# A change to a kernel

A Trainium2 kernel in Tile. Each change is traced through the code before it is run; then its result is given, and at the end why.

## The inputs

From the reference program:

~~~python
kernel_name = 'mk_gnn_resnorm_d2_gnn_r16_d9120f'
def setup_inputs(seed: int=0):
    np.random.seed(seed)
    _w = jnp.asarray
    def _rec_inputs():
        import jax
        import jax.numpy as jnp
        _gk = jax.random.key(seed)
        x = -0.0003713 + 1 * jax.random.normal(jax.random.fold_in(_gk, 1), (6250, 256), jnp.float32)
        src = jax.random.randint(jax.random.fold_in(_gk, 2), (100000,), 0, 6250, jnp.int32)
        dst = jnp.minimum((6250 * jax.random.uniform(jax.random.fold_in(_gk, 3), (100000,)) ** 2.0).astype(jnp.int32), 99999)
        _o = jnp.argsort(dst, stable=True)
        src = src[_o]
        dst = dst[_o]
        edge_type_8 = jax.random.randint(jax.random.fold_in(_gk, 12), (100000,), 0, 8, jnp.int32)
        return (x, src, dst, edge_type_8)
    x, src, dst, edge_type_8 = _rec_inputs()
    def _L0_gnn_setup():
        import jax, jax.numpy as jnp
        import numpy as np
        N, E, D, R, L = (3125, 15625, 256, 8, 3)
        key = jax.random.key(seed)
        k = jax.random.split(key, 7)
        scale = 1.0 / np.sqrt(D)
        x = jax.random.normal(k[0], (N, D), dtype=jnp.float32)
        edge_index = jax.random.randint(k[1], (2, E), 0, N, dtype=jnp.int64)
        edge_type = jax.random.randint(k[2], (E,), 0, R, dtype=jnp.int64)
        W_rel = jax.random.normal(k[3], (L, R, D, D), dtype=jnp.float32) * scale
        W_root = jax.random.normal(k[4], (L, D, D), dtype=jnp.float32) * scale
        bias = jax.random.normal(k[5], (L, D), dtype=jnp.float32) * 0.02
        return {'x': x, 'edge_index': edge_index, 'edge_type': edge_type, 'W_rel': W_rel, 'W_root': W_root, 'bias': bias}
    _L0_gnn_all = _L0_gnn_setup()
    _L0_gnn_in = {k: v for k, v in _L0_gnn_all.items() if k in ('W_rel', 'W_root', 'bias')}
    del _L0_gnn_all
    def _L1_gnn_setup():
        import jax, jax.numpy as jnp
        import numpy as np
        N, IN_CH, HEADS, OUT_CH, E = (3125, 256, 4, 64, 50000)
        key = jax.random.key(seed)
        k1, k2, k3, k4, k5 = jax.random.split(key, 5)
        x = jax.random.normal(k1, (N, IN_CH), dtype=jnp.float32)
        edge_index = jax.random.randint(k2, (2, E), 0, N, dtype=jnp.int64)
        bw = float(np.sqrt(6.0 / (IN_CH + HEADS * OUT_CH)))
        ba = float(np.sqrt(6.0 / (HEADS + OUT_CH)))
        weight = jax.random.uniform(k3, (IN_CH, HEADS * OUT_CH), jnp.float32, -bw, bw)
        attn_l = jax.random.uniform(k4, (HEADS, OUT_CH), jnp.float32, -ba, ba)
        attn_r = jax.random.uniform(k5, (HEADS, OUT_CH), jnp.float32, -ba, ba)
        return {'x': x, 'edge_index': edge_index, 'weight': weight, 'attn_l': attn_l, 'attn_r': attn_r}
    _L1_gnn_all = _L1_gnn_setup()
    _L1_gnn_in = {k: v for k, v in _L1_gnn_all.items() if k in ('weight', 'attn_l', 'attn_r')}
    del _L1_gnn_all
    return {'x': x, 'src': src, 'dst': dst, 'edge_type_8': edge_type_8, 'L0_gnn_W_rel': _L0_gnn_in['W_rel'], 'L0_gnn_W_root': _L0_gnn_in['W_root'], 'L0_gnn_bias': _L0_gnn_in['bias'], 'L1_gnn_weight': _L1_gnn_in['weight'], 'L1_gnn_attn_l': _L1_gnn_in['attn_l'], 'L1_gnn_attn_r': _L1_gnn_in['attn_r']}
~~~

## The kernel

This version passes the check below. Parts that the changes do not touch are left out, as marked.

~~~python
import math
from contextlib import ExitStack
import concourse.bass as bass
import concourse.tile as tile
from concourse import bass_isa, mybir
from concourse.bass import ds
from concourse.masks import make_identity
from concourse._compat import with_exitstack
F32 = mybir.dt.float32
I32 = mybir.dt.int32
BF16 = mybir.dt.bfloat16
AF = mybir.ActivationFunctionType
ALU = mybir.AluOpType
AX = mybir.AxisListType
PSUM = bass.MemoryType.PSUM
DRAM = bass.MemoryType.DRAM
DVE = mybir.EngineType.DVE
P = 128
EPS = 1e-5
GT = 4
# ... lines 21 to 35 stand in the diff
LEAD = 6
GWIN = 256
# ... lines 38 to 44 stand in the diff
        self.CH = (self.T + P - 1) // P
        self.W = []
        for c in range(self.CH * P // WB):
            f = min(1.0, (c + 1) * WB * P / E)
            step = 2.0 * N * f / E
# ... lines 50 to 61 stand in the diff
        return self.reach(range(self.TH, tm)) & self.reach(range(tm, self.T))
    def order(self):
        g = [list(range(k, min(k + GT, self.T))) for k in range(self.TH, self.T, GT)][::-1]
        a = [[t for t in k if t >= self.TM] for k in g if k[-1] >= self.TM]
        b = [[t for t in k if t < self.TM] for k in g if k[0] < self.TM]
        n = max(1, len(b) - LEAD)
        seq, k = [], 0
        for i, g in enumerate(b):
            while k < len(a) and k * n <= i * len(a):
                seq.append((0, a[k]))
                k += 1
            seq.append((1, g))
        return seq + [(0, g) for g in a[k:]]
    def hot_high(self, t):
        return self.N * ((P * (t + 1) + NEAR) / self.E) ** 2
    def hot_low(self, t):
        return self.N * (max(0, P * t - NEAR) / self.E) ** 2 - 1.0
    def hot_tiles(self, n):
        return [t for t in range(self.TH)
                if self.hot_low(t) - 0.01 <= n <= self.hot_high(t) + 0.01]
    def high(self, t):
        return max(self.N * ((P * (t + 1) + MARGIN) / self.E) ** 2, 127.0)
    def low(self, t):
        return self.N * (max(0.0, P * t - MARGIN) / self.E) ** 2 - 1.0
# ... lines 86 to 99 left out
    bias: bass.AP,
    weight: bass.AP,
    attn_l: bass.AP,
    attn_r: bass.AP,
    out: bass.AP,
):
    nc = tc.nc
    N, D = x.shape
    E = src.shape[0]
# ... lines 109 to 115 stand in the diff
    const = ctx.enter_context(tc.tile_pool(name="const", bufs=1))
    dram = ctx.enter_context(tc.tile_pool(name="dram", bufs=1, space=DRAM))
    xs = [x] + [dram.tile([N, D], F32, name=f"x{l}") for l in range(1, L)]
    xb = [None] + [dram.tile([N, 3 * D // 2], F32, name=f"xb{l}") for l in range(1, L)]
    flag = const.tile([1, 1], I32, name="flag")
    fast(tc, const, pl, x, xs, xb, src, dst, edge_type, w_rel, w_root, bias, weight,
         attn_l, attn_r, out, flag)
    bad = nc.values_load(flag[0:1, 0:1], min_val=0, max_val=6 * T + P)
    with tc.If(bad > 0):
        general(tc, x, src, dst, edge_type, w_rel, w_root, bias, weight, attn_l, attn_r, out)
def fast(tc, const, pl, x, xs, xb, src, dst, edge_type, w_rel, w_root, bias, weight,
         attn_l, attn_r, out, flag):
    nc = tc.nc
    N, D = x.shape
    E = src.shape[0]
    L, R = w_rel.shape[0], w_rel.shape[1]
    H, DH = attn_l.shape
    KC = D // P
    NT, T, CH, WMAX = pl.NT, pl.T, pl.CH, pl.WMAX
    KR = KC * R
    with ExitStack() as top:
        tab = top.enter_context(tc.tile_pool(name="tab", bufs=1))
        ident = tab.tile([P, P], F32, name="ident")
        idx = tab.tile([P, CH * P], I32, name="idx")
        key = tab.tile([P, CH * P], F32, name="key")
        pos = tab.tile([1, CH * P], I32, name="pos")
        iota_p = tab.tile([P, 1], F32, name="iota_p")
        eps = tab.tile([P, 1], F32, name="eps")
        bias_b = tab.tile([P, L, D], F32, name="bias_b")
        w1x = tab.tile([P, KC, D + 2 * H], F32, name="w1x")
        altab = tab.tile([P, NT, H], F32, name="altab")
        al3 = tab.tile([P, 3, NT, H], BF16, name="al3")
        ga = tab.tile([P, NT, H], F32, name="ga")
# ... lines 149 to 155 stand in the diff
        hl = tab.tile([P, pl.TH], F32, name="hl")
        dram = top.enter_context(tc.tile_pool(name="lanes", bufs=1, space=DRAM))
        lane = dram.tile([NT * P], I32, name="lane")
        with tc.tile_pool(name="ps_p", bufs=2, space=PSUM) as ps_p:
            tables(tc, pl, ps_p, src, dst, edge_type, ident, idx, key, pos, iota, iota_p,
                   lane, hk, hl, hif, dt, flag, R, H)
        y = dram.tile([NT * P, D], F32, name="y")
        with ExitStack() as s:
            wp = s.enter_context(tc.tile_pool(name="wp", bufs=1))
            sp = s.enter_context(tc.tile_pool(name="sp", bufs=1))
            xp = s.enter_context(tc.tile_pool(name="xp", bufs=3))
            ps_w = s.enter_context(tc.tile_pool(name="ps_w", bufs=4, space=PSUM))
            ps_d = s.enter_context(tc.tile_pool(name="ps_d", bufs=2, space=PSUM))
            ps_t = s.enter_context(tc.tile_pool(name="ps_t", bufs=1, space=PSUM))
            S = [sp.tile([P, KR, n * P + PAD], F32, name=f"S{f}") for f, n in enumerate(NS)]
            hold = {j: sp.tile([P, D], F32, name=f"hold{j}") for j in sorted(pl.shared(pl.TM))}
            nc.vector.memset(eps, EPS)
            for t in S:
                nc.scalar.memzero(t)
            nc.sync.dma_start(bias_b, bias.rearrange("l d -> (l d)").partition_broadcast(P))
            with tc.tile_pool(name="fold", bufs=2) as fp:
                fold_weights(tc, fp, w1x, weight, attn_l, attn_r)
            def load_w(l):
                q = nc.sync if l else nc.scalar
                wr = wp.tile([P, KC, R, D], F32, name="wr")
                wo = wp.tile([P, KC, D], F32, name="wo")
                for k in range(KC):
                    q.dma_start(
# ... lines 184 to 194 stand in the diff
                    with ExitStack() as u:
# ... lines 196 to 203 stand in the diff
        with tc.manual_schedule():
            attention(tc, pl, opn, A, al3, ga, hif, dt, yT0, iota, ident, eps, w1x, altab, y, out, H)
def tables(tc, pl, ps_t, src, dst, edge_type, ident, idx, key, pos, iota, iota_p, lane, hk, hl,
           hif, dt, flag, R, H):
    nc = tc.nc
    E, NT, T, CH, WMAX = pl.E, pl.NT, pl.T, pl.CH, pl.WMAX
    TF = E // P
    with tc.tile_pool(name="prep", bufs=1) as prep:
        make_identity(nc, ident)
        row = prep.tile([P, iota.shape[1]], F32, name="row")
        nc.gpsimd.iota(row, pattern=[[1, iota.shape[1]]], base=0, channel_multiplier=0,
                       allow_small_or_imprecise_dtypes=True)
        nc.gpsimd.iota(iota_p, pattern=[[0, 1]], base=0, channel_multiplier=1,
                       allow_small_or_imprecise_dtypes=True)
        tn = prep.tile([P, CH], F32, name="tn")
        nc.gpsimd.iota(tn, pattern=[[P, CH]], base=0, channel_multiplier=1,
                       allow_small_or_imprecise_dtypes=True)
        nc.scalar.copy(iota, row)
        raw, flt = [], []
        for i, (a, eng) in enumerate(((src, nc.sync), (dst, nc.scalar), (edge_type, nc.sync))):
# ... lines 224 to 229 left out
            if TF < T:
                eng.dma_start(r[n:n + 1, CH - 1], a[E - P:E].unsqueeze(0))
# ... lines 232 to 236 left out
            raw.append(r)
            flt.append(prep.tile([P, CH, P], F32, name=f"flt{i}"))
        sf, df, tf = flt
        parts = [(max(0, CH - 2), CH)]
        while parts[-1][0]:
            parts.append((max(0, parts[-1][0] - 4), parts[-1][0]))
        def turned(o, f, c0, c1):
            pt = ps_t.tile([P, 4 * P], F32, name="pt")
            for c in range(c0, c1):
                nc.tensor.transpose(pt[:, (c - c0) * P:(c - c0 + 1) * P], f[:, c], ident)
            nc.vector.tensor_copy(o[:, c0 * P:c1 * P], pt[:, :(c1 - c0) * P])
        for c0, c1 in parts:
            nc.vector.tensor_copy(sf[:, c0:c1], raw[0][:, c0:c1])
            turned(idx, sf, c0, c1)
        wm = prep.tile([P, CH], F32, name="wm")
        for b, w in enumerate(pl.W):
# ... lines 253 to 256 left out
        lim = float(pl.N) / float(E) ** 2
# ... lines 258 to 261 left out
        nc.vector.tensor_tensor(most, most, wm, ALU.subtract)
# ... lines 263 to 272 left out
        at = prep.tile([P, CH], F32, name="at")
# ... lines 274 to 279 left out
        def place(o, c0, c1):
            m0, m1 = pl.TM // P, (pl.TM + P - 1) // P
# ... lines 282 to 285 left out
            if m0 < m1 and c0 <= m0 < c1:
# ... lines 287 to 289 left out
                nc.vector.tensor_scalar(m, tn[:, m0:m1], float(pl.TM) - 0.5, None, op0=ALU.is_gt)
                nc.vector.tensor_tensor(up, up, o[:, m0:m1], ALU.subtract)
                nc.vector.scalar_tensor_tensor(o[:, m0:m1], up, m, o[:, m0:m1],
                                               op0=ALU.mult, op1=ALU.add)
        for c0, c1 in parts:
            nc.vector.tensor_copy(df[:, c0:c1], raw[1][:, c0:c1])
            nc.scalar.copy(tf[:, c0:c1], raw[2][:, c0:c1])
            nc.vector.tensor_reduce(lo[:, c0:c1], df[:, c0:c1], AX.X, ALU.min)
            nc.vector.tensor_tensor(
                sf[:, c0:c1], df[:, c0:c1],
                lo[:, c0:c1].unsqueeze(2).to_broadcast([P, c1 - c0, P]), ALU.subtract)
# ... lines 301 to 303 left out
            turned(key, sf, c0, c1)
# ... lines 305 to 308 left out
            for c in range(c0, c1):
                nc.tensor.matmul(pr[0:1, (c - c0) * P:(c - c0 + 1) * P], posf[:, c:c + 1], ident,
                                 start=True, stop=True)
            nc.vector.tensor_copy(pos[0:1, c0 * P:c1 * P], pr[0:1, :(c1 - c0) * P])
        ht = prep.tile([P, P], F32, name="ht")
        hi_i = prep.tile([P, pl.TH], I32, name="hi_i")
        nc.vector.scalar_tensor_tensor(ht, df[:, 0], 512.0, tf[:, 0], op0=ALU.mult, op1=ALU.add)
        ph = ps_t.tile([P, 4 * P], F32, name="pt")
        nc.tensor.transpose(ph[:, :P], ht, ident)
        nc.tensor.transpose(ph[:, P:2 * P], df[:, 0], ident)
        nc.vector.tensor_copy(dt, ph[:, P:P + NT])
        hn_i = prep.tile([P, NT], I32, name="hn_i")
        nc.vector.tensor_scalar(hn_i, idx[:, :NT], 7, None, op0=ALU.arith_shift_right)
        nc.vector.tensor_copy(hif, hn_i)
        nc.vector.tensor_scalar(hi_i, idx[:, :pl.TH], 7, None, op0=ALU.arith_shift_right)
        nc.vector.tensor_copy(hl, hi_i)
        nc.vector.scalar_tensor_tensor(hk, hl, float(R), ph[:, :pl.TH], op0=ALU.mult, op1=ALU.add)
        nc.vector.tensor_scalar(hi_i, idx[:, :pl.TH], P - 1, None, op0=ALU.bitwise_and)
        nc.vector.tensor_copy(hl, hi_i)
        if TF < T:
            nc.vector.memset(key[:P - (E - TF * P), T - 1:T], -1.0)
# ... lines 330 to 336 left out
        nc.vector.tensor_tensor(a, hi, lo, ALU.subtract)
# ... lines 338 to 356 left out
        nc.vector.tensor_scalar(b, tn, float(pl.TH) - 0.5, None, op0=ALU.is_lt)
# ... lines 358 to 368 left out
def fold_weights(tc, mp, w1x, weight, attn_l, attn_r):
    nc = tc.nc
    D = weight.shape[0]
    H, DH = attn_l.shape
    KC = D // P
    nc.sync.dma_start(w1x[:, :, :D], weight.rearrange("(k p) e -> p k e", p=P))
    for i, a in enumerate((attn_r, attn_l)):
        t = mp.tile([P, GT, D], F32, name="msg")
        ab, pr = t[:, 0], t[:, 1:1 + KC]
        nc.sync.dma_start(ab, a.rearrange("h d -> (h d)").partition_broadcast(P))
        nc.vector.tensor_tensor(pr, w1x[:, :, :D], ab.unsqueeze(1).to_broadcast([P, KC, D]),
                                ALU.mult)
# ... lines 381 to 387 stand in the diff
    KC = D // P
    R = wr.shape[2]
    NT = pl.NT
    LAST = N - (NT - 1) * P
    NG = len(groups)
    table = xs[l]
    done = ([], [])
    late = {j for f, j in ready if f == 0}
    def rows(j):
        return P if j < NT - 1 else LAST
    def onehot(i):
        g = groups[i][1]
        w = R * pl.W[g[0] // WB]
        oh = op.tile([P, GT, R * pl.WMAX], BF16 if l else F32, name="oh")
        nc.vector.tensor_tensor(
            oh[:, :len(g), :w], iota[:, :w].unsqueeze(1).to_broadcast([P, len(g), w]),
            key[:, g[0]:g[-1] + 1].unsqueeze(2).to_broadcast([P, len(g), w]), ALU.is_equal)
        return oh
    def places(i):
        f, g = groups[i]
        _, v = nc.values_load_multi_w_load_instructions(
            pos[0:1, g[0]:g[-1] + 1], engines=[DVE], min_val=0, max_val=NS[f] * P - 1,
            skip_runtime_bounds_check_because="a remainder of the ring's size")
        return v
    def gather(i):
        g = groups[i][1]
        msg = mp.tile([P, GT, 3 * D // 2 if l else D], F32, name="msg")
        for q, t in enumerate(g):
            nc.gpsimd.indirect_dma_start(
                out=msg[:, q, :], out_offset=None, in_=xb[l] if l else table,
                in_offset=bass.IndirectOffsetOnAxis(ap=idx[:, t:t + 1], axis=0))
        return msg
    def windows(i, msg, oh):
        g = groups[i][1]
        w = R * pl.W[g[0] // WB]
# ... lines 423 to 425 left out
        for n, (q, t) in enumerate(reversed(list(enumerate(g)))):
# ... lines 427 to 429 left out
            for k in range(KC):
                if l == 0:
                    nc.tensor.matmul(pw[:, k * w:(k + 1) * w], msg[:, q, k * P:(k + 1) * P],
                                     oh[:, q, :w], start=True, stop=True)
                    continue
# ... lines 435 to 439 left out
            res.append((q, t, pw))
        return res
    def add(i, wins, vals):
        f, g = groups[i]
        n = NS[f]
        W = pl.W[g[0] // WB]
        for q, t, pw in wins:
            a, b = pl.touched(t)
            o = S[f][:, :, ds(vals[q], W)]
            ins = nc.vector.tensor_tensor(
                o, o, pw.rearrange("p (a b) -> p a b", b=W), ALU.add)
            for j in done[f][-n:]:
                assert j > b
                if all((j - m) % n for m in range(a, b + 1)):
                    tc.declare_no_dep(ins.ins, group=f"used{l}_{f}_{j}",
                                      reason="the window lies in other node tiles of the ring")
            for h, j in ready:
                assert (h != f or j <= b or j in done[f]
                        or j % n not in [m % n for m in range(a, b + 1)])
    def load_rows(j):
        n = rows(j)
        t = xp.tile([P, D], F32, name="xin", bufs=3)
# ... lines 462 to 465 left out
    xres = {}
    def load_residual(j):
        n = rows(j)
        t = xres[j] = xp.tile([P, D], F32, name="xres", bufs=2)
# ... lines 470 to 472 left out
    def turn(t, xT=None):
        pt = ps_t.tile([P, 4 * P], F32, name="pt")
        for k in range(KC):
            nc.tensor.transpose(pt[:, k * P:(k + 1) * P], t[:, k * P:(k + 1) * P], ident)
        if xT is None:
            xT = xp.tile([P, KC, P], F32, name="xT", bufs=4)
        nc.scalar.copy(xT.rearrange("p k n -> p (k n)"), pt[:, :D])
        return xT
    def fold(f, j):
        n = NS[f]
        if j % n == 0 and j:
            nc.vector.tensor_tensor(S[f][:, :, :PAD], S[f][:, :, :PAD], S[f][:, :, n * P:],
                                    ALU.add)
            nc.vector.memset(S[f][:, :, n * P:], 0.0)
    def cols(f, j):
        at = (j % NS[f]) * P
        return S[f][:, :, at:at + P]
    def dense(f, j, xT):
        pd = ps_d.tile([P, 512], F32, name="pd")
        s = cols(f, j)
        for k in range(KC if xT is not None else 0):
            nc.tensor.matmul(pd[:, :D], xT[:, k], wo[:, k], start=(k == 0), stop=False)
            yield
        for k in range(KC):
            for r in range(R):
                i = nc.tensor.matmul(pd[:, :D], s[:, k * R + r], wr[:, k, r],
                                     start=(xT is None and k == r == 0), stop=(k == KC - 1 and r == R - 1))
                tc.add_to_no_dep_group(f"used{l}_{f}_{j}", i.ins)
                if k < KC - 1 or r < R - 1:
                    yield
        done[f].append(j)
        fin.append((f, j, pd))
# ... lines 505 to 510 stand in the diff
            nc.vector.tensor_copy(hold[j], pd[:, :D])
            return
        if j in hold:
            nc.vector.tensor_tensor(pd[:, :D], pd[:, :D], hold[j], ALU.add)
        nc.vector.tensor_tensor(pd[:, :D], pd[:, :D], bias_b[:, l], ALU.add)
        if not final:
            h = xp.tile([P, D], F32, name="h", bufs=2)
            nc.scalar.activation(h, pd[:, :D], AF.Relu)
# ... lines 519 to 531 stand in the diff
        st = xp.tile([P, 6], F32, name="st")
        mv = xp.tile([P, 2], F32, name="mv")
        rs = xp.tile([P, 1], F32, name="rs")
        nc.vector.bn_stats(st, z)
        nc.vector.bn_aggr(mv, st)
        nc.scalar.activation(rs, mv[:, 1:2], AF.Sqrt, bias=eps)
        nc.vector.reciprocal(rs, rs)
        yt = xp.tile([P, 3 * D // 2], F32, name="yt", bufs=2)[:, :D]
        nc.vector.tensor_scalar(yt, z, mv[:, 0:1], rs, op0=ALU.subtract, op1=ALU.mult)
        nc.sync.dma_start(y[j * P:(j + 1) * P, :], yt)
        return yt
    def logits(j, yt):
        if j == 0:
            turn(yt, yT0)
            return
        if prepared:
            opn.append(j)
        yT = turn(yt)
        pt = ps_t.tile([P, 4 * P], F32, name="pt")
        for k in range(KC):
            nc.tensor.matmul(pt[:, :H], yT[:, k], w1x[:, k, D + H:D + 2 * H],
                             start=(k == 0), stop=(k == KC - 1))
# ... lines 554 to 561 stand in the diff
                if t not in lows:
                    lows[t] = hp.tile([P, P], BF16, name="low", bufs=LOWS)
                    nc.vector.tensor_scalar(lows[t], iota[:, :P], hl[:, t:t + 1], None,
                                            op0=ALU.is_equal)
                    gone = list(lows)[:-LOWS]
                    assert not any(u in gone for _, u in pairs[m:] + [k[:2] for k in made])
                oh = hp.tile([P, NT * R], BF16, name="sel", bufs=SELS)
                nc.vector.tensor_scalar(oh, iota[:, :NT * R], float(512 * n), hk[:, t:t + 1],
                                        op0=ALU.add, op1=ALU.is_equal)
                made.append((n, t, oh))
            if m >= SELS - 2:
                n, t, oh = made.pop(0)
                tiles = pl.hot_tiles(n)
                if t == tiles[0]:
                    pc = ps_d.tile([P, 512], F32, name="pd")
                nc.tensor.matmul(pc[:, :NT * R], lows[t], oh, start=(t == tiles[0]),
                                 stop=(t == tiles[-1]))
                if t == tiles[-1]:
                    nc.scalar.copy(A[:, :, n * R:(n + 1) * R],
                                   pc[:, :NT * R].rearrange("p (j r) -> p j r", r=R))
                    nc.vector.tensor_reduce(top[:, n:n + 1], pc[:, :NT * R], AX.X, ALU.max)
            yield
        most = hp.tile([P, 2], F32, name="most")
        nc.vector.tensor_reduce(most[:, 0:1], top, AX.X, ALU.max)
        nc.vector.tensor_scalar(most[:, 0:1], most[:, 0:1], 256.5, None, op0=ALU.is_gt)
        nc.vector.memset(most[:, 1:2], 1.0)
        pt = ps_t.tile([P, 4 * P], F32, name="pt")
        nc.tensor.matmul(pt[0:1, 0:1], most[:, 0:1], most[:, 1:2], start=True, stop=True)
        nc.vector.tensor_copy(most[0:1, 0:1], flag)
        nc.vector.tensor_tensor(most[0:1, 0:1], most[0:1, 0:1], pt[0:1, 0:1], ALU.add)
        nc.vector.tensor_copy(flag, most[0:1, 0:1])
        yield
    def products():
        B = GT
        loads = [range(a, min(a + B, NT)) for a in range(0, NT, B)]
        def load(js):
            t = mp.tile([P, GT, 3 * D // 2 if l else D], F32, name="msg")[:, :, :D]
            full = len(js) if js[-1] < NT - 1 or LAST == P else len(js) - 1
            if full < len(js):
                nc.vector.memset(t[:, full], 0.0)
                nc.sync.dma_start(t[:LAST, full], table[(js[0] + full) * P:N, :])
            if full:
# ... lines 604 to 620 stand in the diff
                    nc.sync.dma_start(x3[:LAST, full], xb[l][(js[0] + full) * P:N, :])
                if full:
                    nc.sync.dma_start(x3[:, :full], xb[l][js[0] * P:(js[0] + full) * P, :].rearrange(
                        "(t p) d -> p t d", p=P))
                yield
# ... lines 626 to 640 stand in the diff
                                         stop=(j == js[-1] and c == 2))
            yield
            if m == 0:
                nc.vector.tensor_copy(sums, ph[:, :HH * D])
            else:
                nc.vector.tensor_tensor(sums, sums, ph[:, :HH * D], ALU.add)
        pt = ps_t.tile([P, 4 * P], F32, name="pt")
        for h in range(HH):
            for k in range(KC):
                nc.tensor.transpose(pt[:, (h * KC + k) * P:(h * KC + k + 1) * P],
                                    sums[:, h * D + k * P:h * D + (k + 1) * P], ident)
        for k in range(KC):
            for h in range(HH):
                o = cols(1, 0)[:, k * R:(k + 1) * R, h * HN:(h + 1) * HN]
                q = (h * KC + k) * P
                nc.vector.tensor_tensor(
                    o, o, pt[:, q:q + P].rearrange("p (n r) -> p r n", r=R), ALU.add)
        yield
    al3, ga, hif, yT0, lane, dst, iota_p = att
    prepared, opn = [], [0]
    def prepare():
        low, high = halves(A)
        prepared.append(True)
        split3(nc, xp, al3.rearrange("p c j h -> p c (j h)"), altab.rearrange("p j h -> p (j h)"))
# ... lines 665 to 667 left out
        for m in range(len(parts) + 2):
            todo = []
            if 0 <= m - 1 < len(parts):
                js = parts[m - 1]
                e = slice(js[0] * P, (js[-1] + 1) * P)
                t = ints.pop(m - 1)
                for k, o in enumerate((low, high)):
                    nc.vector.tensor_scalar(o[:, e], t[:, k * B * P:k * B * P + len(js) * P],
                                            iota_p, None, op0=ALU.is_equal)
            if m < len(parts):
                js = parts[m]
                t = hp.tile([P, GT, D], F32, name="ints")
                ints[m] = t.rearrange("p a d -> p (a d)").bitcast(I32)
                e = slice(js[0] * P, (js[-1] + 1) * P)
                for k, a in enumerate((lane, dst)):
                    nc.sync.dma_start(ints[m][:, k * B * P:k * B * P + len(js) * P],
                                      a[e].partition_broadcast(P))
            if m >= 2:
                js = parts[m - 2]
                t = hp.tile([P, GT, D], F32, name="picks").rearrange("p a d -> p (a d)")
                mask = t[:, :len(js) * NT].rearrange("p (a b) -> p a b", b=NT)
                nc.vector.tensor_tensor(
                    mask, iota[:, :NT].unsqueeze(1).to_broadcast([P, len(js), NT]),
                    hif[:, js[0]:js[-1] + 1].unsqueeze(2).to_broadcast([P, len(js), NT]),
                    ALU.is_equal)
                for j0 in range(js[0], js[-1] + 1, 2):
# ... lines 694 to 702 left out
                    todo.append((j0, n, pb))
            yield
# ... lines 705 to 712 left out
            yield
    last = {}
    for (f, j), i in ready.items():
        if f == 0 or j not in late:
            last[j] = (i, f)
    fetch = {}
    for j, (i, f) in last.items():
        fetch.setdefault(max(0, i - 5), []).append(j)
    early = {}
    for j, (i, f) in last.items():
        early.setdefault(max(0, i - 2), []).append(j)
# ... lines 724 to 730 stand in the diff
        nc.vector.memset(altab, 0.0)
    for i in range(NG + 5):
# ... lines 733 to 739 stand in the diff
        for j in sorted(fetch.get(i, []), reverse=True):
            held[j] = load_rows(j)
        if i < NG:
            msg = gather(i)
            vals = places(i)
        if i + AHEAD < NG:
            ohs.append(onehot(i + AHEAD))
        for j, yt in [t for k, t in log if k <= i - 2]:
            logits(j, yt)
        log = [(k, t) for k, t in log if k > i - 2]
        for f, j, pd in fin:
            yt = finish(f, j, pd)
            clear(f, j)
            if yt is not None:
                log.append((i, (j, yt)))
# ... lines 755 to 760 stand in the diff
                turned.pop(0)
                break
# ... lines 763 to 768 stand in the diff
            xTs[j] = turn(held.pop(j))
        for f, j in sorted((k for k, r in ready.items() if r == i), key=lambda k: -k[1]):
            fold(f, j)
            kept = f == 1 and j in late
# ... lines 773 to 779 stand in the diff
    st = pool.tile([P, n, 6], F32, name=f"st_{tag}")
    mv = pool.tile([P, n, 2], F32, name=f"mv_{tag}")
    rs = pool.tile([P, n], F32, name=f"rs_{tag}")
    for t in range(n):
        nc.vector.bn_stats(st[:, t], z[:, t])
        nc.vector.bn_aggr(mv[:, t], st[:, t])
    nc.scalar.activation(rs, mv[:, :, 1], AF.Sqrt, bias=eps)
    nc.vector.reciprocal(rs, rs)
    for t in range(n):
        nc.vector.tensor_scalar(o[:, t], z[:, t], mv[:, t, 0:1], rs[:, t:t + 1],
                                op0=ALU.subtract, op1=ALU.mult)
def store(nc, out, o, j0, g):
    N = out.shape[0]
    NT = (N + P - 1) // P
    last = N - (NT - 1) * P
# ... lines 795 to 798 left out
    if full < g:
        nc.sync.dma_start(out[(j0 + full) * P:N, :], o[:last, full])
def softmax(nc, a, s, m, g, H):
    nc.vector.scalar_tensor_tensor(a, s, 0.01, s, op0=ALU.mult, op1=ALU.max)
    nc.vector.tensor_reduce(m, a, AX.X, ALU.max)
    nc.vector.tensor_tensor(a, a, m.unsqueeze(2).to_broadcast([P, g, H]), ALU.subtract)
# ... lines 805 to 808 left out
def halves(A):
    v = A.rearrange("p j s -> p (j s)")
    n = v.shape[1] // 2
    return v[:, :n], v[:, n:]
def split3(nc, pool, o, v):
    r = pool.tile(list(v.shape), F32, name="rest", bufs=1)
    nc.vector.tensor_copy(o[:, 0], v)
    nc.vector.tensor_tensor(r, v, o[:, 0], ALU.subtract)
    nc.vector.tensor_copy(o[:, 1], r)
    nc.vector.tensor_tensor(r, r, o[:, 1], ALU.subtract)
    nc.vector.tensor_copy(o[:, 2], r)
def attention(tc, pl, opn, A, al3, ga, hif, dt, yT0, iota, ident, eps, w1x, altab, y, out, H):
    nc = tc.nc
    NT = pl.NT
    D = y.shape[1]
    KC = D // P
    DH = D // H
    NL = len(opn)
    HD = H * DB
    assert HD == P
    G = min(7, 512 // ((NL + 1) * 3 * H))
    with ExitStack() as s:
        q1 = s.enter_context(tc.tile_pool(name="q1", bufs=1))
        q2 = s.enter_context(tc.tile_pool(name="q2", bufs=2))
# ... lines 833 to 836 left out
        low, high = halves(A)
        parts = [range(a, min(a + G, NT)) for a in range(0, NT, G)]
        parts = parts[1:-1] + parts[:1] + parts[-1:]
        def rows_of(js):
# ... lines 841 to 844 left out
        ygs = {c: rows_of(parts[c]) for c in range(3)}
        ohd = q1.tile([P, NT, DB], F32, name="ohd")
        nc.vector.tensor_tensor(ohd, iota[:, :DB].unsqueeze(1).to_broadcast([P, NT, DB]),
                                dt.unsqueeze(2).to_broadcast([P, NT, DB]), ALU.is_equal)
        mask = q1.tile([P, NT, NL], F32, name="mask")
        for n, j in enumerate(opn):
# ... lines 851 to 854 left out
        for k in range(KC):
            nc.scalar.copy(
# ... lines 857 to 863 left out
        assert opn[0] == 0
        for n, j in enumerate(opn[1:]):
# ... lines 866 to 877 left out
        nc.scalar.copy(xt, pz[:, :DH])
# ... lines 879 to 882 left out
        for js in parts:
            g, e = len(js), slice(js[0], js[-1] + 1)
            pg = ps_1.tile([P, 512], F32, name="p1")
            for u, t in enumerate(js):
# ... lines 887 to 907 left out
        for c, js in enumerate(parts):
# ... lines 909 to 912 left out
        def weighted(js):
            g = len(js)
            bt = q2.tile([P, G, P], F32, name="bt")
            for u0 in range(0, g, 4):
                n = min(4, g - u0)
                pb = ps_2.tile([P, 512], F32, name="p2")
                for u in range(n):
                    nc.tensor.transpose(pb[:, u * P:(u + 1) * P],
                                        bn[:, js[0] + u0 + u].rearrange("p h d -> p (h d)"), ident)
                nc.scalar.copy(bt[:, u0:u0 + n].rearrange("p n q -> p (n q)"), pb[:, :n * P])
# ... lines 923 to 963 left out
        pos = {0: weighted(parts[0])}
        prev = None
        for c in range(n + 1):
            if c + 1 < n:
                pos[c + 1] = weighted(parts[c + 1])
            if c < n:
                z = summed(parts[c], pos.pop(c), ygs.pop(c))
                if c + 3 < n:
                    ygs[c + 3] = rows_of(parts[c + 3])
# ... lines 973 to 980 left out
def general(tc, x, src, dst, edge_type, w_rel, w_root, bias, weight, attn_l, attn_r, out):
    nc = tc.nc
    N, D = x.shape
    E = src.shape[0]
    L, R = w_rel.shape[0], w_rel.shape[1]
    H, DH = attn_l.shape
    KC = D // P
    NT = (N + P - 1) // P
    NP = NT * P
    EB = P * GK
    NB = (E + EB - 1) // EB
    NFB = E // EB
    TP = (E - NFB * EB) // GK
    assert TP * GK == E - NFB * EB
    LAST = N - (NT - 1) * P
    AW = NP + GWIN
    TW = D + H
    CW = GCW
    with ExitStack() as ctx:
        const = ctx.enter_context(tc.tile_pool(name="gconst", bufs=1))
        dram = ctx.enter_context(tc.tile_pool(name="gdram", bufs=1, space=DRAM))
        ident = const.tile([P, P], F32, name="gident")
        make_identity(nc, ident)
        iota = const.tile([P, GWIN], F32, name="giota")
        nc.gpsimd.iota(iota, pattern=[[1, GWIN]], base=0, channel_multiplier=0,
# ... lines 1006 to 1008 left out
        bias_sb = const.tile([P, L, KC], F32, name="gbias")
        with nc.allow_non_contiguous_dma("768 biases"):
            nc.scalar.dma_start(bias_sb, bias.rearrange("l (k p) -> p l k", p=P))
        xr = dram.tile([N * R, D], F32, name="xr")
        tab = dram.tile([N, TW], F32, name="gtab")
        tab_l = dram.tile([N, H], F32, name="gtab_l")
# ... lines 1015 to 1017 left out
        def load_x(t, c0, nt):
            full = nt if c0 + nt < NT or LAST == P else nt - 1
            if full < nt:
                nc.vector.memset(t[:, full, :], 0.0)
                nc.sync.dma_start(t[:LAST, full, :], x[(c0 + full) * P:N, :])
# ... lines 1023 to 1026 left out
        with ExitStack() as s:
            idxp = s.enter_context(tc.tile_pool(name="gidxp", bufs=1))
            wp = s.enter_context(tc.tile_pool(name="gw", bufs=1))
            p2 = s.enter_context(tc.tile_pool(name="gp2", bufs=2))
            ps_t = s.enter_context(tc.tile_pool(name="gps_t", bufs=2, space=PSUM))
            ps_m = s.enter_context(tc.tile_pool(name="gps_m", bufs=3, space=PSUM))
            ps_w = s.enter_context(tc.tile_pool(name="gps_w", bufs=2, space=PSUM))
            idx = idxp.tile([P, NB, GK], I32, name="gidx_t")
# ... lines 1035 to 1044 left out
            with tc.tile_pool(name="gprep", bufs=1) as prep:
                ty = prep.tile([P, NB, GK], I32, name="gty")
                dsti = prep.tile([P, NB, GK], I32, name="gdsti")
                load_edges(idx, src, 0)
                load_edges(ty, edge_type, 0)
                load_edges(dsti, dst, -1)
                nc.vector.tensor_scalar(idx, idx, float(R), None, op0=ALU.mult)
                nc.vector.tensor_tensor(idx, idx, ty, ALU.add)
# ... lines 1053 to 1066 left out
                nc.vector.tensor_tensor(
                    rel, rel, mx[:, 0].unsqueeze(2).to_broadcast([P, NB, GK]), ALU.subtract)
                nc.vector.tensor_copy(lo_i, mx[:, 0])
                nc.vector.tensor_tensor(mm[:, 0], mx[:, 1], mx[:, 0], ALU.subtract)
# ... lines 1071 to 1074 left out
            def dense(l, wr, wo):
                for c in range((NP + CW - 1) // CW):
# ... lines 1077 to 1080 left out
                    if l == 0:
                        xin = p2.tile([P, CW // P, D], F32, name="gxin")
                        load_x(xin, n0 // P, nt)
                        for t in range(nt):
                            pt = ps_t.tile([P, KC, P], F32, name="gpt")
                            for k in range(KC):
                                nc.tensor.transpose(pt[:, k], xin[:, t, k * P:(k + 1) * P], ident)
                            nc.vector.tensor_copy(xT[:, :, t * P:(t + 1) * P], pt)
                    else:
                        for k in range(KC):
                            nc.scalar.activation(xT[:, k, :cw], agg[:, k, n0:n0 + cw], AF.Relu,
                                                 bias=bias_sb[:, l - 1, k:k + 1])
                    for o in range(KC):
                        pr = ps_m.tile([P, CW], F32, name="gpm")
                        for k in range(KC):
                            nc.tensor.matmul(pr[:, :cw], wo[:, k, o * P:(o + 1) * P],
                                             xT[:, k, :cw], start=(k == 0), stop=(k == KC - 1))
                        nc.vector.tensor_copy(agg[:, o, n0:n0 + cw], pr[:, :cw])
                    for t in range(nt):
                        j = n0 // P + t
                        rows = P if j < NT - 1 else LAST
                        st = p2.tile([P, R, D], F32, name="gst")
                        for q in range(R // 2):
                            pm = ps_m.tile([P, CW], F32, name="gpm")
                            for k in range(KC):
                                nc.tensor.matmul(pm, xT[:, k, t * P:(t + 1) * P],
                                                 wr[:, k, 2 * q:2 * q + 2, :],
# ... lines 1108 to 1110 left out
                        nc.sync.dma_start(
                            xr[j * P * R:(j * P + rows) * R, :].rearrange("(n r) d -> n r d", r=R),
                            st[:rows])
            def edges():
                with tc.For_i(0, NB) as b:
# ... lines 1116 to 1120 left out
                    nc.vector.tensor_copy(ib, idx[:, ds(b, 1), :].rearrange("p b k -> p (b k)"))
# ... lines 1122 to 1127 left out
                    with tc.For_i(0, more + 1) as i:
                        at = nc.s_assert_within(lo + i * GWIN, 0, NP - 1)
                        oh = p2.tile([P, GK, GWIN], F32, name="goh")
                        nc.vector.tensor_tensor(
                            oh, iota.unsqueeze(1).to_broadcast([P, GK, GWIN]),
# ... lines 1133 to 1141 left out
            for l in range(L):
                wr = wp.tile([P, KC, R, D], F32, name="gwr")
                wo = wp.tile([P, KC, D], F32, name="gwo")
                for k in range(KC):
                    nc.sync.dma_start(
                        wr[:, k], w_rel[l, :, k * P:(k + 1) * P, :].rearrange("r p e -> p r e"))
                    nc.sync.dma_start(wo[:, k], w_root[l, k * P:(k + 1) * P, :])
                dense(l, wr, wo)
                edges()
        hold = ctx.enter_context(tc.tile_pool(name="ghold", bufs=1))
        q1 = ctx.enter_context(tc.tile_pool(name="gq1", bufs=1))
        q2 = ctx.enter_context(tc.tile_pool(name="gq2", bufs=2))
        ps_a = ctx.enter_context(tc.tile_pool(name="gps_a", bufs=2, space=PSUM))
        w_sb = hold.tile([P, KC, D], F32, name="gw_sb")
        nc.sync.dma_start(w_sb, weight.rearrange("(k p) e -> p k e", p=P))
        attn = hold.tile([P, 2, D], F32, name="gattn")
        for i, a in enumerate((attn_l, attn_r)):
            nc.sync.dma_start(attn[:, i], a.rearrange("h d -> (h d)").partition_broadcast(P))
        y = hold.tile([P, NT, D], F32, name="gy")
        gidx = hold.tile([P, 2, NT], I32, name="ggidx")
        for i, a in enumerate((src, dst)):
# ... lines 1163 to 1167 left out
            nc.sync.dma_start(ei[NT - 1:NT, :LAST], a[(NT - 1) * P:N].unsqueeze(0))
            nc.vector.tensor_copy(ef, ei)
            pe = ps_a.tile([P, NT], F32, name="gpe")
            nc.tensor.transpose(pe, ef, ident[:NT, :NT])
            nc.vector.tensor_copy(gidx[:, i], pe)
        for j in range(NT):
            rows = P if j < NT - 1 else LAST
# ... lines 1175 to 1177 left out
            for k in range(KC):
                nc.scalar.activation(hT[:, k], agg[:, k, j * P:(j + 1) * P], AF.Relu,
                                     bias=bias_sb[:, L - 1, k:k + 1])
            z = q2.tile([P, 1, D], F32, name="gz")
            ph = ps_a.tile([P, KC, P], F32, name="gph")
            for k in range(KC):
                nc.tensor.transpose(ph[:, k], hT[:, k], ident)
            nc.vector.tensor_tensor(z[:, 0], xin[:, 0], ph.rearrange("p k d -> p (k d)"), ALU.add)
            layernorm(nc, q2, y[:, j:j + 1], z, 1, eps, "ga")
            py = ps_a.tile([P, KC, P], F32, name="gph")
            for k in range(KC):
                nc.tensor.transpose(py[:, k], y[:, j, k * P:(k + 1) * P], ident)
# ... lines 1190 to 1205 left out
        for j in range(NT):
# ... lines 1207 to 1219 left out
            pd = q2.tile([P, 1, H, DH], F32, name="gpd")
# ... lines 1221 to 1233 left out
def kernel(**inputs):
# ... lines 1235 to 1239 left out
    for name in _INS:
        a = _np.ascontiguousarray(inputs[name])
        arrays[f"in_{name}_dram"] = a
        args.append(nc.dram_tensor(f"in_{name}_dram", a.shape, mybir.dt.from_np(a.dtype),
                                   kind="ExternalInput").ap())
    shape = inputs["x"].shape
    args.append(nc.dram_tensor("out_0_dram", shape, F32, kind="ExternalOutput").ap())
# ... lines 1247 to 1250 left out
~~~

## The check

Each version is built for the chip and then run in the instruction-level simulator with its race detector on. The run must end, and the outputs must be finite and agree with the reference within bounds. A version can fail by a data race, a semaphore race, a deadlock, NaN or inf, wrong values, a read of memory that it has not written, or a refusal by the build. The simulator fills memory that was never written with NaN and refuses most reads of bytes that still belong to an earlier tile. Tile gives a tile its slot at its first write; tiles of one tag take their slots in the order in which the code first writes them, while other ready work may be reordered; a deadlock over slots is found when the kernel is built. The race detector takes semaphore waits and drains, with what follows from them, as order. Queue order serves between TensorE's matmuls and transposes, except in the row-tile case below; on another engine it does not order a compute instruction's write after an earlier compute instruction's read, whatever the distance. It also counts as data races, when nothing orders them, two engines on one PSUM bank and 32-partition quadrant, reads included; two matmuls from different row tiles of one tiling mode into one bank and quadrant; and two Pool instructions in which different Q7 cores both read or both write the same 16 partitions, the cores being counted from each operand's start partition. A wait on an engine's compute instruction covers its earlier compute instructions. Most reads of SBUF or PSUM bytes last written under another tensor's name are refused, padding included.

## Change 1, to the kernel above

~~~diff
--- before.py
+++ after.py
@@ -21,15 +21,15 @@
 NS = (4, 3)
 PAD = 32
 MARGIN = 800
-HOT = 32
+HOT = 16, 32
 SELS = 6
 LOWS = 15
-COUNT_AT = 8
-HOT_AT = 148, 130
+COUNT_AT = 46, 8
+HOT_AT = 130, 130
 NEAR = 450
 DB = 32
 PREP_AT = 164
-BUFS = 8, 8, 6
+BUFS = 8, 7, 6
 PIECE = 6
 WB = 32
 AHEAD = 4
@@ -38,7 +38,7 @@
 GK = 8
 GCW = 512
 class Plan:
-    def __init__(self, N, E, R):
+    def __init__(self, N, E, R, hot, TM=None):
         self.N, self.E = N, E
         self.NT = (N + P - 1) // P
         self.T = (E + P - 1) // P
@@ -50,12 +50,14 @@
             self.W.append(min(PAD, math.ceil(P * step + 5 * math.sqrt(P) * step + 2)))
         self.WMAX = max(self.W)
         self.TH = 0
-        while self.hot_high(self.TH) < HOT - 0.01:
+        while self.hot_high(self.TH) < hot - 0.01:
             self.TH += 1
         self.TH -= self.TH % GT
         mid = (self.T + self.TH) // 2
         self.TM = min(range(mid - 16, mid + 16),
                       key=lambda t: (len(self.shared(t)), abs(t - mid)))
+        if TM is not None:
+            self.TM = TM
     def reach(self, tiles):
         return {j for t in tiles for j in range(self.touched(t)[0], self.touched(t)[1] + 1)}
     def shared(self, tm):
@@ -109,7 +111,7 @@
     L, R = w_rel.shape[0], w_rel.shape[1]
     H, DH = attn_l.shape
     KC = D // P
-    pl = Plan(N, E, R)
+    pl = Plan(N, E, R, HOT[1])
     NT, T, CH, WMAX = pl.NT, pl.T, pl.CH, pl.WMAX
     LAST = N - (NT - 1) * P
     assert R * WMAX * KC <= 512 and E >= NT * P and NT <= P
@@ -149,7 +151,7 @@
         hif = tab.tile([P, NT], F32, name="hif")
         dt = tab.tile([P, NT], F32, name="dt")
         yT0 = tab.tile([P, KC, P], F32, name="yT0")
-        A = tab.tile([P, NT, HOT * R], BF16, name="A")
+        A = tab.tile([P, NT, HOT[1] * R], BF16, name="A")
         psi = top.enter_context(tc.tile_pool(name="psi", bufs=1, space=PSUM))
         iota = psi.tile([P, max(R * WMAX, NT * R)], F32, name="iota")
         hk = tab.tile([P, pl.TH], F32, name="hk")
@@ -184,11 +186,15 @@
                         wr[:, k], w_rel[l, :, k * P:(k + 1) * P, :].rearrange("r p e -> p r e"))
                     q.dma_start(wo[:, k], w_root[l, k * P:(k + 1) * P, :])
                 return wr, wo
-            groups = pl.order()
-            ready = {}
-            for i, (f, g) in enumerate(groups):
-                for j in pl.reach(g):
-                    ready[f, j] = i
+            first = Plan(N, E, R, HOT[0], pl.TM)
+            work = {}
+            for p in (first, pl):
+                groups = p.order()
+                ready = {}
+                for i, (f, g) in enumerate(groups):
+                    for j in p.reach(g):
+                        ready[f, j] = i
+                work[p] = groups, ready
             with tc.manual_schedule():
                 for l in range(L):
                     wr, wo = load_w(l)
@@ -196,8 +202,9 @@
                         op = u.enter_context(tc.tile_pool(name=f"op{l}", bufs=AHEAD + 2))
                         hp = u.enter_context(tc.tile_pool(name=f"hp{l}", bufs=1))
                         mp = u.enter_context(tc.tile_pool(name=f"mp{l}", bufs=BUFS[min(l, len(BUFS) - 1)]))
+                        p = pl if l else first
                         opn = layer(
-                            tc, pl, l, l == L - 1, groups, ready, S, hold, A, hk, hl, idx, key,
+                            tc, p, first, l, l == L - 1, *work[p], S, hold, A, hk, hl, idx, key,
                             pos, iota, ident, wr, wo, bias_b, x, xs, xb, eps, w1x, altab, y,
                             (al3, ga, hif, yT0, lane, dst, iota_p), flag,
                             mp, op, xp, hp, ps_w, ps_d, ps_t, H)
@@ -381,7 +388,7 @@
         for k in range(KC):
             nc.vector.tensor_reduce(w1x[:, k, D + i * H:D + (i + 1) * H],
                                     pr[:, k].rearrange("p (h d) -> p h d", h=H), AX.X, ALU.add)
-def layer(tc, pl, l, final, groups, ready, S, hold, A, hk, hl, idx, key, pos, iota, ident, wr, wo,
+def layer(tc, pl, first, l, final, groups, ready, S, hold, A, hk, hl, idx, key, pos, iota, ident, wr, wo,
           bias_b, x, xs, xb, eps, w1x, altab, y, att, flag, mp, op, xp, hp, ps_w, ps_d, ps_t, H):
     nc = tc.nc
     N, D = x.shape
@@ -505,6 +512,14 @@
     def clear(f, j):
         i = nc.scalar.memzero(cols(f, j))
         tc.add_to_no_dep_group(f"used{l}_{f}_{j}", i.ins)
+    splits = []
+    def split(j, pd, t, o):
+        r = xp.tile([P, D], F32, name="xres", bufs=2)
+        nc.vector.scalar_tensor_tensor(r, pd[:, :D], 0.0, o[:, 0], op0=ALU.max, op1=ALU.subtract)
+        nc.scalar.copy(o[:, 1], r)
+        yield
+        nc.vector.tensor_tensor(o[:, 2], r, o[:, 1], ALU.subtract)
+        nc.sync.dma_start(xb[l + 1][j * P:j * P + rows(j), :], t[:rows(j)])
     def finish(f, j, pd):
         n = rows(j)
         if f == 1 and j in late:
@@ -519,13 +534,8 @@
             nc.sync.dma_start(xs[l + 1][j * P:j * P + n, :], h[:n])
             t = xp.tile([P, 3 * D // 2], F32, name="yt", bufs=2)
             o = t.bitcast(BF16).rearrange("p (c d) -> p c d", c=3)
-            r = xp.tile([P, D], F32, name="rest", bufs=1)
-            nc.vector.tensor_scalar(o[:, 0], pd[:, :D], 0.0, None, op0=ALU.max)
-            nc.vector.scalar_tensor_tensor(r, pd[:, :D], 0.0, o[:, 0], op0=ALU.max,
-                                           op1=ALU.subtract)
-            nc.vector.tensor_copy(o[:, 1], r)
-            nc.vector.tensor_tensor(o[:, 2], r, o[:, 1], ALU.subtract)
-            nc.sync.dma_start(xb[l + 1][j * P:j * P + n, :], t[:n])
+            nc.scalar.activation(o[:, 0], pd[:, :D], AF.Relu)
+            splits.append(split(j, pd, t, o))
             return
         z = xp.tile([P, D], F32, name="h", bufs=2)
         nc.vector.scalar_tensor_tensor(z, pd[:, :D], 0.0, xres.pop(j), op0=ALU.max, op1=ALU.add)
@@ -554,8 +564,13 @@
         nc.vector.tensor_copy(altab[:, j], pt[:, :H])
     def count():
         lows, made, pc = {}, [], None
-        top = hp.tile([P, HOT], F32, name="top")
-        pairs = [(n, t) for n in range(HOT) for t in pl.hot_tiles(n)]
+        nodes = range(HOT[0])
+        if l:
+            nodes = [n for n in range(HOT[1])
+                     if n >= HOT[0] or pl.hot_tiles(n) != first.hot_tiles(n)]
+        top = hp.tile([P, HOT[1]], F32, name="top")
+        nc.vector.memset(top, 0.0)
+        pairs = [(n, t) for n in nodes for t in pl.hot_tiles(n)]
         for m in range(len(pairs) + SELS - 2):
             if m < len(pairs):
                 n, t = pairs[m]
@@ -604,17 +619,17 @@
                 nc.sync.dma_start(t[:, :full], table[js[0] * P:(js[0] + full) * P, :].rearrange(
                     "(t p) d -> p t d", p=P))
             return t
-        HH = HOT * R // P
-        HN = HOT // HH
+        HH = HOT[min(l, 1)] * R // P
+        HN = P // R
         sums = hp.tile([P, HH * D], F32, name="sums")
-        x3 = hp.tile([P, GT, 3 * D // 2], F32, name="x3")
+        x3 = hp.tile([P, GT, 3 * D // 2], F32, name="x3") if l else None
         rows_of, ph, m = {} if l else {0: load(loads[0])}, None, 0
         yield
         for m, js in enumerate(loads):
             g = len(js)
-            part = x3.rearrange("p a d -> p (a d)").bitcast(BF16).rearrange(
-                "p (a c d) -> p c a d", c=3, d=D)
             if l:
+                part = x3.rearrange("p a d -> p (a d)").bitcast(BF16).rearrange(
+                    "p (a c d) -> p c a d", c=3, d=D)
                 full = g if js[-1] < NT - 1 or LAST == P else g - 1
                 if full < g:
                     nc.vector.memset(x3[:, full], 0.0)
@@ -626,15 +641,17 @@
             else:
                 if m + 1 < len(loads):
                     rows_of[m + 1] = load(loads[m + 1])
-                t = rows_of.pop(m)[:, :g]
-                nc.scalar.copy(part[:, 0, :g], t)
-                nc.vector.tensor_tensor(t, t, part[:, 0, :g], ALU.subtract)
-                nc.scalar.copy(part[:, 1, :g], t)
+                t = rows_of.pop(m)
+                a = hp.tile([P, GT, P], F32, name="counts")
+                nc.scalar.copy(a[:, :g], A[:, js[0]:js[-1] + 1, :P])
                 yield
-                nc.vector.tensor_tensor(part[:, 2, :g], t, part[:, 1, :g], ALU.subtract)
             ph = ps_d.tile([P, 512], F32, name="pd")
             for h in range(HH):
                 for n, j in enumerate(js):
+                    if l == 0:
+                        nc.tensor.matmul(ph[:, :D], a[:, n], t[:, n], start=(n == 0),
+                                         stop=(j == js[-1]))
+                        continue
                     for c in range(3):
                         nc.tensor.matmul(ph[:, h * D:(h + 1) * D], A[:, j, h * P:(h + 1) * P],
                                          part[:, c, n], start=(n == c == 0),
@@ -724,7 +741,7 @@
     held, turned, xTs = {}, [], {}
     ohs = [onehot(i) for i in range(min(AHEAD, NG))]
     fin, log = [], []
-    counting = count() if l == 0 else iter(())
+    counting = count() if l < 2 else iter(())
     hot = products()
     prep = prepare() if final else iter(())
     if final:
@@ -733,7 +750,7 @@
         ahead = i >= PREP_AT and (i >= NG or groups[i][0] == 1)
         if ahead:
             next(prep, None)
-        for _ in range(2 if i >= COUNT_AT else 0):
+        for _ in range(2 if i >= COUNT_AT[min(l, 1)] else 0):
             next(counting, None)
         if i >= HOT_AT[min(l, 1)]:
             next(hot, None)
@@ -755,6 +772,8 @@
         fin.clear()
         if i < NG:
             wins = windows(i, msg, ohs.pop(0))
+        for p in splits:
+            next(p)
         n = PIECE * max(1, len(turned)) if i < NG else KC * (R + 1)
         while turned and n > 0:
             if next(turned[0], False) is False:
@@ -763,6 +782,9 @@
             n -= 1
         if i < NG:
             add(i, wins, vals)
+        for p in splits:
+            next(p, None)
+        splits.clear()
         if ahead:
             next(prep, None)
         for j in sorted(early.get(i, []), reverse=True):
@@ -773,7 +795,7 @@
             if final and not kept:
                 load_residual(j)
             turned.append(dense(f, j, None if kept else xTs.pop(j)))
-    assert not (turned or fin or log or held or xTs)
+    assert not (splits or turned or fin or log or held or xTs)
     assert next(counting, None) is None and next(hot, 0) == 0 and next(prep, None) is None
     return sorted(opn)
 def layernorm(nc, pool, o, z, n, eps, tag):
~~~

### Trace

1. Hunks in order.
- Constants: `HOT` 16/32, `COUNT_AT` 46/8, `HOT_AT` 130/130, layer 1 `mp` 8 to 7 slots.
- `Plan` takes `hot` and `TM`; `pl` and `A` keep 32.
- `first` (hot 16, same `TM`) drives layer 0 with its own `groups` and `ready`.
- `split`: deferred DVE/ACT work on `pd` (`ps_d`, 2 slots), `r` (tag `xres`, 2), `t` (tag `yt`, 2), store to `xb`.
- `finish`: `o[:, 0]` moves to ScalarE.
- `count`: node list per layer, `top` memset.
- `products`: `HH` 1 in layer 0, no `x3` there, new `counts` tile, fp32 matmuls into `ph[:, :D]`.
- Loop: counting in layers 0 and 1, two passes over `splits`, extended assert.

2. Plans. `hot_high(t) < 15.99` needs 128(t+1)+450 < 5058.06. 128·36 = 4608 < 4608.06, so `first.TH` = 36. For 31.99 the bound is 6704.3/128 = 52.4, so `pl.TH` = 52. Both are multiples of `GT`, so group boundaries coincide; T = 782 gives about 187 groups against 183. Can a tile below 36 hold node 16, which layer 0 does not count? `hot_high(35)+0.01` = 15.9996, so no. `hold` is keyed from `pl.shared(pl.TM)`; `first` gets the same `TM`, and the four extra groups lie near node tile 0, far from it, so `late` finds the same keys.

3. Tiles 36..51 through windows in layer 0. `idx`, `key`, `pos` are written for all `parts`, chunks 0..6. Their width is W[1] = ceil(1.31+0.58+2) = 4; the node spread in tile 51 is about 128·0.00825 = 1.06, which fits in 4. The use of `b = tn < pl.TH - 0.5` is in lines left out.

4. Does counting end before `products` reads `A`? Nodes per tile are about 0.1645t+1.08. Layer 0, t 0..35: about 142 pairs, plus 5 steps, two per trip from 46, ends near i = 119 < 130. The same sum for the old kernel gives about 275 pairs, 8+140 = 148, which agrees with the old `HOT_AT[0]`. Layer 1: `hot_low(36)` = 9.81, so nodes 10..31 are counted: about 132 pairs from tiles 36..51 and 31 from tiles 27..35, ending near i = 92 < 130.

5. Who writes `A`. Layer 0 writes columns 0..127 (n 0..15) for all 49 j, and reads `A[:, js, :P]` only. Layer 1 rewrites columns 80..127 and first writes 128..255 (node 31 has tile 51, `hot_high` 31.56) before reading h = 0, 1. Nodes 0..9 have equal tile lists in both plans and keep their layer 0 counts. `top` columns not reduced into are covered by `nc.vector.memset(top, 0.0)`. Layer 1's pairs are the tail of the old list and layer 0's a subset, so the span of live `lows` does not exceed what `LOWS` held.

6. Layer 0 products. `a[:, n]` is 128×128 fp32, `t[:, n]` 128×256 fp32, both SBUF; the output of 256 columns fits one bank; `start=(n == 0)` opens each group. Last load js = [48]: `memset(t[:, full], 0.0)` covers rows 106..127, and start and stop fall on one matmul. `counts` has one slot: copy m, yield, matmuls m, yield, copy m+1, so its readers precede the next write. `t` of load m+1 lives about three trips, four other `msg` tiles, under 8 slots. `HN` = 128/8 = 16, equal to the old 32/2. The add into `cols(1, 0)` comes near i = 130+27 = 157. Node tile 3 shares ring slot 0; its last edge tile is about 187, about group 57 of `b`, i near 116, so it is cleared before 157, and (1, 0) is ready only near the last groups.

7. Could a third `r` wait on a slot whose last reader is later on DVE? The dense loop has `turned.pop(0)` then `break`, so `fin` gains at most one entry per trip; `splits` holds one, and `splits.clear()` follows both halves in that trip. `load_residual` runs only when `final`, where `finish` makes no split. One live `r` against 2 slots.

8. `ps_d` slots. `pd` is now last read in `split`'s first half, placed before the dense loop that opens the next `pd`. At the top of a trip one dense or finished `pd` is live, plus `pc` or `ph`; step 4 shows these two never overlap. Peak 2. The DVE read has one PSUM input, and `o[:, 0]` is bf16 in SBUF. ScalarE and DVE both read the bank; by the Trainium skill, "PSUM — Partial Sum Buffer", that collides if concurrent. The DVE op consumes `o[:, 0]`, so it waits on the second activation, which covers the activation for `h`. `clear` writes SBUF only. `r` is formed from the stored `o[:, 0]`, so the three parts still sum to the Relu; the DMA follows the write of `o[:, 2]`.

9. SBUF per partition, each tile rounded to 32 bytes; WMAX = ceil(16+7.07+2) = 26.
- `const` 32; `tab` 46304 (`A` 25088, three tables 10752, rest 10464); `wp` 18432; `S` 34816+26624 = 61440.
- `xp`: xin 3072, xres 2048, xT 4096, h 2048, yt 3072, statistics 288, `rest` now 800 (only `split3`, 196 floats) = 15424.
- Fixed total 141632, plus `hold`.
- Layer 1: `op` 6·1664 = 9984, `mp` 7·6144 = 43008, `hp` 2048+6144+3840+4800+128+32 = 16992; sum 69984; total 211616.
- `hold`: near e = 53400 the two margins span 1600·0.067 = 107 nodes, under 128, and `TM` minimises the count, so one tile, 1024; `touched` itself is left out. Total 212640.
- The Trainium skill, "SBUF — State Buffer", gives about 208 KiB (about 212,800) usable: about 200 bytes spare. The old layer 0 came to 141856+19968+32768+16992+1024 = 212608, 32 bytes less, which is consistent with one `hold`.
- New layer 0 drops `x3` and half of `sums` and adds 2048; layer 2 loses 224.

10. The asserts in `add` depend on the interleave, which shifts slightly with 4 more `b` groups (n about 90 against 86); with `touched` left out they cannot be run by hand.

11. Weighing. No step led to a failure. The tightest place is layer 1's SBUF, closed by `BUFS = 8, 7, 6` with about 200 bytes spare on an approximate limit. The riskiest new access is `split`'s late read of `pd`, closed by `for p in splits: next(p)` standing before the dense loop and by the `break`. The remaining exposure is a refusal at build, by space or an assert. The version is expected to pass.

Verdict before the run: it passes the check (chance of passing: 77 in 100).

### Result

The version passed the check. It also gave the right result on a Trainium2 chip.

## Why change 1 passed

A near version deadlocked:

~~~text
DeadlockException: Deadlock detected!
Tile pd_3400 (needed by I-3401, InstMatmult from kernel.py::501) is waiting for a slot of tag 'pd' (without tag= or offset=, a tile's tag is its name) of pool 'ps_d' (bufs=2); all of that tag's slots are held by pd_3276, pd_3352.
Tile msg_3884 (needed by I-3887, InstDMACopy from kernel.py::423) is waiting for a slot of tag 'msg' (without tag= or offset=, a tile's tag is its name) of pool 'mp0' (bufs=8); all of that tag's slots are held by msg_3425, msg_3483, msg_3543, msg_3604, msg_3660, msg_3718, msg_3779, msg_3831.
If the tiles on a line above must be live at the same time, raise bufs= for their tag or give some of them another tag.
[cut]
~~~

From that version to this one:

~~~diff
--- before.py
+++ after.py
@@ -773,4 +773,6 @@
         if i < NG:
             wins = windows(i, msg, ohs.pop(0))
+        for p in splits:
+            next(p)
         n = PIECE * max(1, len(turned)) if i < NG else KC * (R + 1)
         while turned and n > 0:
@@ -781,6 +783,7 @@
         if i < NG:
             add(i, wins, vals)
-        for _ in range(1 if i < NG else 2):
-            splits[:] = [p for p in splits if next(p, False) is None]
+        for p in splits:
+            next(p, None)
+        splits.clear()
         if ahead:
             next(prep, None)
~~~

The fragile place is tag `pd` in `ps_d`, which has two slots. The change moves the last read of a finished `pd` out of `finish` into `split`'s `scalar_tensor_tensor(r, pd[:, :D], ...)`. The rule comes from the code and the message: a slot frees only after its tile's last reader, so that reader must not be queued behind work needing a third `pd`. `for p in splits: next(p)` issues the read before the dense loop, so at most one dense `pd` and one `pc` or `ph` are live. In the earlier kernel, `finish` made these reads itself, also ahead of that loop.

The near version advanced `splits` only after `add(i, wins, vals)`. A matmul, likely the first of a new `dense`, wanted pd_3400 while pd_3276 and pd_3352 held both slots. These are likely the finished tile and a counting `pc`; the message does not say which is which. `add` writes `S[f]` at a run-time offset and is excused only from tiles in `done[f]`, so it likely waited on the new `dense` matmuls. Those waited for the slot, and the slot waited for the VectorE read behind `add`. `pc` could not finish either, since its remaining matmuls were behind the stalled one. The `msg` line in `mp0` is likely the gathers backing up.

The trace in hindsight. Step 8 decided it: it placed the last read of `pd` before the dense loop and counted a peak of 2, and step 11 named `for p in splits: next(p)` as the closing line. It did not follow the cycle through `add` that this line prevents. Steps 3, 6 and 10 rested on left-out lines (the use of `b`, `touched`), and step 9 guessed one `hold` tile against an approximate limit. The result settles the open doubts: the build found room in SBUF, the asserts in `add` held for the new interleave, and the values matched. The about 200 bytes spare are not shown by any run.

To carry over. When a tile's last read is deferred to a later point of a loop, count the live tiles of its tag at the next allocation. Check that the deferred read is not queued on its engine behind an instruction that waits on the one needing the slot.
